# A change to a kernel

A Trainium2 kernel in Tile for eight cores. Each change is traced through the code before it is run; then its result is given, and at the end why.

## The inputs

From the reference program:

~~~python
kernel_name = 'mk_seq_preln_d1_jaxref_r4_d279df'
_drawn_inputs = setup_float32
def setup_float32(seed: int=0):
    np.random.seed(seed)
    _w = jnp.asarray
    def _L0_attn_setup():
        import jax, jax.numpy as jnp
        import numpy as np
        N_HEADS = 16
        def _rope_tables(C, d_head):
            i = jnp.arange(d_head // 2, dtype=jnp.float32)
            theta = jnp.power(10000.0, -2.0 * (i - 1.0) / d_head)
            ang = jnp.arange(C, dtype=jnp.float32)[:, None] * theta[None, :]
            return (jnp.cos(ang), jnp.sin(ang))
        def _rotate(t, cos, sin):
            te, to = (t[..., 0::2], t[..., 1::2])
            re = te * cos - to * sin
            ro = te * sin + to * cos
            return jnp.stack([re, ro], axis=-1).reshape(t.shape)
        key = jax.random.key(0)
        k1, k2, k3 = jax.random.split(key, 3)
        B, C, D = (2, 512, 256)
        x = jax.random.normal(k1, (B, C, D), dtype=jnp.float32)
        Wqkv = jax.random.normal(k2, (D, 3 * D), dtype=jnp.float32) * 0.02
        Wout = jax.random.normal(k3, (D, D), dtype=jnp.float32) * 0.02
        bout = jnp.zeros((D,), dtype=jnp.float32)
        return {'x': x, 'Wqkv': Wqkv, 'Wout': Wout, 'bout': bout}
    _L0_attn_in = _L0_attn_setup()
    def _L0_ffn_setup():
        import jax, jax.numpy as jnp
        import numpy as np
        D_MODEL = 256
        EXPERT_DIM = 128
        N_EXPERTS = 8
        TOP_K = 2
        def _sq_relu(h):
            return jnp.square(jax.nn.relu(h))
        key = jax.random.key(0)
        ks = jax.random.split(key, 6)
        s = 0.02
        x = jax.random.normal(ks[0], (2, 512, D_MODEL), dtype=jnp.float32)
        Ws1 = jax.random.normal(ks[1], (D_MODEL, EXPERT_DIM), dtype=jnp.float32) * s
        Ws2 = jax.random.normal(ks[2], (EXPERT_DIM, D_MODEL), dtype=jnp.float32) * s
        W1 = jax.random.normal(ks[3], (N_EXPERTS, D_MODEL, EXPERT_DIM), dtype=jnp.float32) * s
        W2 = jax.random.normal(ks[4], (N_EXPERTS, EXPERT_DIM, D_MODEL), dtype=jnp.float32) * s
        Wr = jax.random.normal(ks[5], (D_MODEL, N_EXPERTS), dtype=jnp.float32) * s
        return {'x': x, 'Ws1': Ws1, 'Ws2': Ws2, 'W1': W1, 'W2': W2, 'Wr': Wr}
    _L0_ffn_in = _L0_ffn_setup()
    _d = {'L0_attn_x': _L0_attn_in['x'], 'L0_attn_Wqkv': _L0_attn_in['Wqkv'], 'L0_attn_Wout': _L0_attn_in['Wout'], 'L0_attn_bout': _L0_attn_in['bout'], 'L0_ffn_Ws1': _L0_ffn_in['Ws1'], 'L0_ffn_Ws2': _L0_ffn_in['Ws2'], 'L0_ffn_W1': _L0_ffn_in['W1'], 'L0_ffn_W2': _L0_ffn_in['W2'], 'L0_ffn_Wr': _L0_ffn_in['Wr']}
    _x0 = _d['L0_attn_x']
    _d['L0_attn_x'] = jax.random.normal(jax.random.fold_in(jax.random.key(0), 1), (8, 1024, 256), dtype=_x0.dtype)
    del _x0
    return _d
def setup_float32(seed=0):
    import zlib
    import numpy as np
    out = dict(_drawn_inputs(seed))
    spreads = {'L0_attn_bout': (0.0, 0.1)}
    factors = {}
    for name, (base, spread) in spreads.items():
        noise = np.random.default_rng([zlib.crc32(name.encode()), seed]).standard_normal(out[name].shape)
        drawn = base * np.exp(spread * noise) if base else spread * noise
        out[name] = jnp.asarray(drawn.astype(out[name].dtype))
    for name, factor in factors.items():
        out[name] = (out[name] * factor).astype(out[name].dtype)
    return out
def setup_inputs():
    return {k: jnp.asarray(v).astype(jnp.bfloat16) for k, v in setup_float32(0).items()}
~~~

## The kernel

This version passes the check below.

~~~python
import ml_dtypes
import numpy as np
from concourse import mybir, bass
import concourse.tile as tile
AF = mybir.ActivationFunctionType
ALU = mybir.AluOpType
ET = mybir.EngineType
F32 = mybir.dt.float32
BF = mybir.dt.bfloat16
C, D, H, DH, E, F = 1024, 256, 16, 16, 8, 128
CORES = ("core_a", "core_b", "hbm")
CHUNKS = [(0, 2), (2, 2), (4, 2), (6, 1), (7, 1)]
STREAM = [(0, 0), (1, 0), (0, 1), (0, 2), (0, 3), (1, 1), (1, 2), (1, 3)] + [(c, g) for c in (2, 3, 4) for g in range(4)]
BIG = 1.0e30
EPS = 1e-5
def input_shard_spec():
    return {"L0_attn_x": (CORES, None, None)}
def _tables():
    i = np.arange(DH // 2, dtype=np.float32)
    theta = np.power(np.float32(10000.0), np.float32(-2.0) * (i - np.float32(1.0)) / np.float32(DH)).astype(np.float32)
    ang = (np.arange(C, dtype=np.float32)[:, None] * theta[None, :]).astype(np.float32)
    cos, sin = np.cos(ang.astype(np.float64)), np.sin(ang.astype(np.float64))
    cs = np.zeros((32, C), np.float32)
    for d in range(DH):
        cs[d] = cos[:, d // 2]
        cs[16 + d] = (-1.0 if d % 2 == 0 else 1.0) * sin[:, d // 2]
    cs = np.tile(cs, (4, 1))
    ident = np.eye(128, dtype=np.float32)
    perm = np.zeros((128, 128), np.float32)
    for b in range(4):
        for j in range(16):
            perm[32 * b + j, 32 * b + j] = 1.0
            perm[32 * b + (j ^ 1), 32 * b + 16 + j] = 1.0
    r = np.arange(128)
    dup = ((r[:, None] // 32 == r[None, :] // 32) & (r[:, None] % 16 == r[None, :] % 16)).astype(np.float32)
    sel = np.zeros((128, 8, 128), np.float32)
    for e in range(8):
        sel[e, e, :] = -BIG
    bf = ml_dtypes.bfloat16
    small = np.concatenate([ident, perm, dup], axis=1).astype(bf)
    return small, cs.astype(bf), sel.reshape(128, -1)[:8].astype(bf)
def _rounds(q0, nq):
    segs = [("d", kt, q0, nq) for kt in range(8)]
    segs += [("n", kt, max(q0, kt), q0 + nq - max(q0, kt)) for kt in reversed(range(q0 + nq))]
    rounds, cur, used = [], [], 0
    for s in segs:
        if used + s[3] > 4:
            rounds.append((cur, used * 128))
            cur, used = [], 0
        cur.append(s + (used * 128,))
        used += s[3]
    rounds.append((cur, used * 128))
    return rounds
def kernel(tc, ins, outs):
    nc = tc.nc
    out = outs[0]
    small_n, cs_n, sel_n = _tables()
    small_d = nc.inline_tensor(small_n)
    cs_d = nc.inline_tensor(cs_n)
    sel_d = nc.inline_tensor(sel_n)
    x_d = ins["L0_attn_x"]
    with (
        tc.tile_pool(name="const", bufs=1) as cp,
        tc.tile_pool(name="exps", bufs=16) as ep,
        tc.tile_pool(name="work", bufs=2) as wp,
        tc.tile_pool(name="dram", bufs=2, space=bass.MemoryType.DRAM) as dp_pool,
        tc.tile_pool(name="sc", bufs=3, space=bass.MemoryType.PSUM) as scp,
        tc.tile_pool(name="yb", bufs=1, space=bass.MemoryType.PSUM) as ybp,
        tc.tile_pool(name="ms", bufs=1, space=bass.MemoryType.PSUM) as msp,
        tc.manual_schedule(engines={ET.PE, ET.Activation, ET.DVE, ET.Pool}),
    ):
        x_sb = cp.tile([128, 8, D], BF, name="x_sb")
        xv = x_d[0].rearrange("(t p) d -> p t d", p=128)
        wqkv = cp.tile([128, 2, 3 * D], BF, name="wqkv")
        wv = ins["L0_attn_Wqkv"][:, :].rearrange("(k p) n -> p k n", p=128)
        small = cp.tile([128, 384], BF, name="small")
        cs = cp.tile([128, C], BF, name="cs")
        nc.sync.dma_start(out=x_sb[:, 0:2, :], in_=xv[:, 0:2, :])
        nc.scalar.dma_start(out=small[:], in_=small_d[:, :])
        nc.scalar.dma_start(out=wqkv[:], in_=wv)
        for t in range(1, 4):
            nc.sync.dma_start(out=x_sb[:, 2 * t:2 * t + 2, :], in_=xv[:, 2 * t:2 * t + 2, :])
        nc.sync.dma_start(out=cs[:], in_=cs_d[:, :])
        ident, perm, dup = small[:, 0:128], small[:, 128:256], small[:, 256:384]
        eps = cp.tile([128, 8], F32, name="eps")
        nc.vector.memset(eps[:], EPS)
        mhalf = cp.tile([128, 8], F32, name="mhalf")
        nc.vector.memset(mhalf[:], -0.5)
        warm = cp.tile([128, 8], F32, name="warm")
        nc.scalar.activation(warm[:], eps[:], AF.Exp)
        ones = cp.tile([1, 128], BF, name="ones")
        nc.vector.memset(ones[:], 1.0)
        pad1 = cp.tile([128, 64], BF, name="pad1")
        nc.vector.memset(pad1[:], 0.0)
        nc.vector.memset(pad1[:, 16:32], 1.0)
        nc.vector.memset(pad1[:, 48:64], 1.0)
        pad16 = cp.tile([128, 32], BF, name="pad16")
        nc.vector.memset(pad16[:], 1.0)
        warmp = cp.tile([128, 8], F32, name="warmp")
        nc.gpsimd.tensor_tensor(warmp[:, 0:1], eps[:, 0:1], mhalf[:, 0:1], op=ALU.pow)
        wz = cp.tile([128, 256], BF, name="wz")
        nc.vector.memset(wz[:], 0.5)
        cols = [0]
        fz = ybp.tile([128, 512], F32, name="ybt", tag="yb")
        def warm_up(n):
            for i in range(n):
                nc.tensor.matmul(fz[:, 0:256], wz[:, 0:128], wz[:], start=True, stop=True)
        def keep_warm(yb, n):
            for i in range(n):
                nc.tensor.matmul(yb[0:32, 256:512], wz[:, 0:32], wz[:], start=False, stop=True, skip_group_check=True)
        def mm4(o, w, rhs, start, stop):
            cols[0] += rhs.shape[-1]
            for r in range(4):
                nc.tensor.matmul(o[32 * r:32 * r + 32], w[:, 32 * r:32 * r + 32], rhs, start=start, stop=stop)
        def rstd_of(mv, n):
            ve = wp.tile([128, 8], F32, name="ve")
            nc.vector.tensor_scalar(ve[:, :n], mv[:, :n, 1], EPS, None, op0=ALU.add)
            rs = wp.tile([128, 8], F32, name="rs", bufs=4)
            nc.gpsimd.tensor_tensor(rs[:, :n], ve[:, :n], mhalf[:, :n], op=ALU.pow)
            return rs
        def stats(src, n):
            st = wp.tile([128, 2, 6], F32, name="st")
            mv = wp.tile([128, 2, 2], F32, name="mv", bufs=4)
            for j in range(n):
                nc.vector.bn_stats(st[:, j, :], src[:, j, :])
            for j in range(n):
                nc.vector.bn_aggr(mv[:, j, :], st[:, j, :])
            return mv, rstd_of(mv, n)
        def norm(src, n, mr=None, second=None):
            mv, rs = mr or stats(src, n)
            xn = wp.tile([128, 2, D], BF, name="xn", bufs=3)
            for j in range(n):
                (second if second is not None and j else nc.vector).tensor_scalar(xn[:, j, :], src[:, j, :], mv[:, j, 0:1], rs[:, j:j + 1], op0=ALU.subtract, op1=ALU.mult)
            return xn
        rawq = cp.tile([128, 4, C], BF, name="rawq")
        rawk = cp.tile([128, 4, C], BF, name="rawk")
        raws = (rawq, rawk)
        qp = cp.tile([128, 4, C], BF, name="qp")
        kp = cp.tile([128, 4, C], BF, name="kp")
        kd = cp.tile([128, 4, C], BF, name="kd")
        v = cp.tile([128, 8, H, 48], BF, name="v")
        xnT = cp.tile([128, 2, C], BF, name="xnT")
        kraw, qraw = rawk, rawq
        def misc():
            return msp.tile([128, 512], F32, name="mst", tag="ms")
        wqk = cp.tile([128, 2, 2, H, 32], BF, name="wqk")
        def prep_wqk():
            for s in range(2):
                for k in range(2):
                    src = wqkv[:, k, s * D + 64:(s + 1) * D].rearrange("p (h i two) -> p h i two", h=12, two=2)
                    dst = wqk[:, s, k, 4:].rearrange("p h (b i two) -> p h b i two", b=2, two=2)
                    nc.gpsimd.tensor_copy(dst[:, :, 0].rearrange("p h i two -> p h (i two)"), src.rearrange("p h i two -> p h (i two)"))
                    nc.gpsimd.tensor_copy(dst[:, :, 1, :, 0], src[:, :, :, 1])
                    nc.gpsimd.tensor_copy(dst[:, :, 1, :, 1], src[:, :, :, 0])
        def proj_mm(g, s, c0, n, ps):
            cols[0] += 2 * n
            for k in range(2):
                for r in range(4):
                    h = 4 * g + r
                    w = wqkv[:, k, s * D + h * 16:s * D + h * 16 + 32] if g == 0 else wqk[:, s, k, h, :]
                    nc.tensor.matmul(ps[32 * r:32 * r + 32, :n], w, xnT[:, k, c0:c0 + n], start=k == 0, stop=k == 1)
        def proj(g, s, hf):
            sl = slice(hf * 512, (hf + 1) * 512)
            ps = misc()
            proj_mm(g, s, hf * 512, 512, ps)
            nc.vector.tensor_copy(raws[s][:, g, sl], ps[:])
            if g:
                (nc.gpsimd if s else nc.vector).tensor_tensor((qp, kp)[s][:, g, sl], raws[s][:, g, sl], cs[:, sl], op=ALU.mult)
        def permute(g, s, c0, n):
            sl = slice(c0, c0 + n)
            ps = misc()
            mm4(ps[:, :n], perm, raws[s][:, g, sl], True, True)
            nc.vector.tensor_tensor((qp, kp)[s][:, g, sl], ps[:, :n], cs[:, sl], op=ALU.mult)
        def kdup(g, c0, n):
            sl = slice(c0, c0 + n)
            ps = misc()
            mm4(ps[:, :n], dup, kp[:, g, sl], True, True)
            nc.vector.tensor_copy(kd[:, g, sl], ps[:, :n])
        def vproj(t2):
            ps = misc()
            for j in range(2):
                t = t2 * 2 + j
                for k in range(2):
                    mm4(ps[:, j * 256:(j + 1) * 256], xnT[:, k, t * 128:(t + 1) * 128], wqkv[:, k, 2 * D:], k == 0, k == 1)
            nc.vector.tensor_copy(v[:, t2 * 2:t2 * 2 + 2, :, 16:32], ps[:].rearrange("p (t h d) -> p t h d", t=2, h=H))
        mr, xns = {}, {}
        def qstats(t):
            mr[t] = stats(x_sb[:, 2 * t:2 * t + 2, :], 2)
        def qnorm(t):
            xns[t] = norm(x_sb[:, 2 * t:2 * t + 2, :], 2, mr[t])
        def qT(t):
            xn = xns[t]
            tp = misc()
            tp = tp[:].bitcast(BF).rearrange("p (k t) -> p k t", k=4)
            for j in range(2):
                for k in range(2):
                    nc.tensor.transpose(tp[:, k, j * 128:(j + 1) * 128], xn[:, j, k * 128:(k + 1) * 128], ident)
            if t:
                nc.vector.tensor_copy(xnT[:, :, t * 256:(t + 1) * 256], tp[:, 0:2, :])
            else:
                nc.vector.tensor_copy(xnT[:, 0, 0:256], tp[:, 0, :])
                nc.scalar.copy(xnT[:, 1, 0:256], tp[:, 1, :])
        def qP(t):
            sl = slice(t * 256, (t + 1) * 256)
            if t == 0:
                ps = scp.tile([128, 2, 512], F32, name="sct", tag="sc")
                proj_mm(0, 0, 0, 256, ps[:, 0, :])
                nc.scalar.copy(rawq[:, 0, sl], ps[:, 0, 0:256])
                ps2 = scp.tile([128, 2, 512], F32, name="sct", tag="sc")
                proj_mm(0, 1, 0, 256, ps2[:, 0, :])
                nc.vector.tensor_copy(rawk[:, 0, sl], ps2[:, 0, 0:256])
            else:
                ps = ybp.tile([128, 512], F32, name="ybt", tag="yb") if t < 3 else misc()
                proj_mm(0, 1, t * 256, 256, ps[:, 256:512])
                nc.vector.tensor_copy(rawk[:, 0, sl], ps[:, 256:512])
                if t == 1:
                    proj_mm(0, 0, t * 256, 256, ps[:, 0:256])
                    nc.vector.tensor_copy(rawq[:, 0, sl], ps[:, 0:256])
        qstats(0)
        qstats(1)
        qnorm(0)
        warm_up(20)
        qT(0)
        qnorm(1)
        qstats(2)
        warm_up(3)
        qP(0)
        qT(1)
        warm_up(3)
        qnorm(2)
        wout = cp.tile([128, 2, 4, D], BF, name="wout")
        bout = cp.tile([1, D], BF, name="bout")
        w1 = cp.tile([128, 9, 2, F], BF, name="w1")
        w2 = cp.tile([128, 9, D], BF, name="w2")
        wr = cp.tile([128, 2, E], BF, name="wr")
        sel = cp.tile([8, 8, F], BF, name="sel")
        def late_loads():
            for r, j in [(r, j) for r in range(4) for j in range(2)]:
                nc.sync.dma_start(out=wout[32 * r + 16 * j:32 * r + 16 * j + 16, j, :, :], in_=ins["L0_attn_Wout"][:, :].rearrange("(g q p) n -> q p g n", g=4, q=4)[r])
            nc.sync.dma_start(out=boutb[:], in_=ins["L0_attn_bout"][:].rearrange("(a n) -> a n", a=1).partition_broadcast(128))
            nc.sync.dma_start(out=bout[:], in_=ins["L0_attn_bout"][:].rearrange("(a n) -> a n", a=1))
            nc.sync.dma_start(out=wr[:], in_=ins["L0_ffn_Wr"][:, :].rearrange("(k p) e -> p k e", p=128))
            nc.sync.dma_start(out=sel[:], in_=sel_d[:, :].rearrange("p (e f) -> p e f", e=8))
            nc.sync.dma_start(out=w1[:, 0], in_=ins["L0_ffn_Ws1"][:, :].rearrange("(k p) f -> p k f", p=128))
            for e in range(8):
                nc.sync.dma_start(out=w1[:, 1 + e], in_=ins["L0_ffn_W1"][e].rearrange("(k p) f -> p k f", p=128))
            nc.sync.dma_start(out=w2[:, 0], in_=ins["L0_ffn_Ws2"][:, :])
            nc.sync.dma_start(out=w2[:, 1:], in_=ins["L0_ffn_W2"][:, :, :].rearrange("e p d -> p e d"))
        xb = cp.tile([128, 7, D], F32, name="xb")
        boutb = cp.tile([128, D], BF, name="boutb")
        def add_bias(t):
            nc.gpsimd.tensor_tensor(xb[:, t, :], x_sb[:, t, :], boutb[:], op=ALU.add)
        def memsets():
            nc.gpsimd.memset(v[:, :, :, 0:16], 0.0)
            nc.gpsimd.memset(v[:, :, :, 32:48], 0.0)
            nc.gpsimd.memset(wout[:], 0.0)
            prep_wqk()
            late_loads()
        P = lambda *a: lambda: proj(*a)
        jobs = [
            [lambda: qP(1), lambda: qstats(3), lambda: qT(2), lambda: qnorm(3)],
            [lambda: qP(2), lambda: qT(3), memsets],
            [lambda: qP(3)],
            [lambda: permute(0, 1, 0, 512)],
            [lambda: permute(0, 0, 0, 512)],
            [lambda: kdup(0, 0, 512)],
            [lambda: vproj(0)],
            [lambda: vproj(1)],
            [P(1, 1, 0)],
            [P(1, 0, 0)],
            [P(1, 1, 1)],
            [lambda: kdup(1, 0, 512)],
        ]
        for g in (2, 3):
            jobs += [[P(g, 1, 0)], [P(g, 0, 0)], [P(g, 1, 1)], [lambda g=g: kdup(g, 0, 512)]]
        jobs += [[P(0, 0, 1)], [lambda: permute(0, 0, 512, 512)], [lambda: permute(0, 1, 512, 512)], [lambda: kdup(0, 512, 512)]]
        for g in range(1, 4):
            jobs += [[P(g, 0, 1)], [lambda g=g: kdup(g, 512, 512)]]
        jobs += [[lambda: vproj(2)], [lambda: vproj(3)]]
        for t in range(7):
            jobs[22 + t].insert(0, lambda t=t: add_bias(t))
        yn = cp.tile([128, 5, 4, 128], BF, name="yn")
        def scores(g, rnd):
            segs, used = rnd
            sc = [scp.tile([128, 2, 512], F32, name="sct", tag="sc") for _ in range(2)]
            for kind, kt, qt, n, c0 in segs:
                for r in range(4):
                    if kind == "d":
                        ks, qs, p = kraw, qraw, slice(32 * r, 32 * r + 16)
                    else:
                        ks, qs, p = kd, qp, slice(32 * r, 32 * r + 32)
                    nc.tensor.matmul(sc[r // 2][:, r % 2, c0:c0 + n * 128], ks[p, g, kt * 128:(kt + 1) * 128], qs[p, g, qt * 128:(qt + n) * 128], start=True, stop=True)
            ets = []
            for i in range(2):
                et = ep.tile([128, 2, 512], BF, name="et", tag="et")
                nc.scalar.activation(et[:, :, :used], sc[i][:, :, :used], AF.Exp, scale=0.25)
                for kind, kt, qt, n, c0 in segs:
                    if kind == "n" and kt == qt:
                        a = et[:, :, c0:c0 + 128]
                        nc.gpsimd.affine_select(out=a, in_=a, pattern=[[0, 2], [1, 128]], compare_op=ALU.is_ge, fill=0.0, base=0, channel_multiplier=-1)
                ets.append(et)
            return ets
        seen = set()
        dq, chain, late, live = [], [], [], []
        def fill():
            if jobs:
                for j in jobs.pop(0):
                    j()
        def accumulate(c, g, rnd, ets, yb, last):
            q0, nq = CHUNKS[c]
            segs, used = rnd
            parts = [(kind, kt, qt + i - q0, c0 + i * 128) for kind, kt, qt, n, c0 in segs for i in range(n)]
            for m, (kind, kt, j, c0) in enumerate(parts):
                for r in range(4):
                    rhs = ets[r // 2][:, r % 2, c0:c0 + 128]
                    a = 16 - 16 * j
                    if kind == "d":
                        lhs = (pad1[:, 32:64] if j else pad1[:, 16:48]) if nq == 2 else pad16[:]
                    else:
                        lhs = v[:, kt, 4 * g + r, a:a + 32]
                    st = (c, g, r) not in seen
                    seen.add((c, g, r))
                    o0 = 128 if kind == "d" else 0
                    nc.tensor.matmul(yb[32 * r:32 * r + 32, o0:o0 + 128], lhs, rhs, start=st, stop=last and m == len(parts) - 1, skip_group_check=True)
        recs = {}
        def early_rec(c, g, yb):
            recs[c, g] = wp.tile([128, 128], F32, name="rec")
            dq.append(lambda: nc.vector.reciprocal(recs[c, g][:], yb[:, 128:256]))
        def finish(c, g, yb):
            if (c, g) in recs:
                while dq:
                    dq.pop(0)()
                nc.vector.tensor_tensor(yn[:, c, g, :], yb[:, 0:128], recs[c, g][:], op=ALU.mult)
                return
            ys = wp.tile([128, 256], F32, name="ys")
            rec = wp.tile([128, 128], F32, name="rec0")
            nc.vector.tensor_copy(ys[:], yb[:, 0:256])
            def norm_part():
                nc.vector.reciprocal(rec[:], ys[:, 128:256])
                nc.vector.tensor_tensor(yn[:, c, g, :], ys[:, 0:128], rec[:], op=ALU.mult)
            dq.append(norm_part)
        def post(c):
            q0, nq = CHUNKS[c]
            tail = c == len(CHUNKS) - 1
            S = {}
            n = nq * 128
            def j_wout(j):
                if j == 0:
                    S["x1"] = wp.tile([128, 2, D], F32, name="x1")
                ps = misc()
                for g in range(4):
                    mm4(ps[:, 0:256], yn[:, c, g, :], wout[:, j, g, :], g == 0, g == 3)
                nc.vector.tensor_tensor(S["x1"][:, j, :], ps[:, 0:256], xb[:, q0 + j, :], op=ALU.add)
                if j == nq - 1:
                    S["mr"] = stats(S["x1"], nq)
            def j_xn():
                S["xn"] = norm(S["x1"], nq, S["mr"])
            def j_xT():
                S["xT"] = wp.tile([128, 2, 256], BF, name="xT")
                ps = misc()[:].bitcast(BF).rearrange("p (k t) -> p k t", k=4)
                for j in range(nq):
                    for k in range(2):
                        nc.tensor.transpose(ps[:, k, j * 128:(j + 1) * 128], S["xn"][:, j, k * 128:(k + 1) * 128], ident)
                nc.vector.tensor_copy(S["xT"][:, :, :n], ps[:, 0:2, :n])
            def j_route():
                ps = misc()
                for j in range(nq):
                    for k in range(2):
                        nc.tensor.matmul(ps[:, j * 8:(j + 1) * 8], S["xT"][:, k, j * 128:(j + 1) * 128], wr[:, k, :], start=k == 0, stop=k == 1)
                lg = wp.tile([128, 2, 8], F32, name="lg")
                nc.vector.tensor_copy(lg[:, :nq, :].rearrange("p a b -> p (a b)"), ps[:, :nq * 8])
                mx = wp.tile([128, 2, 8], F32, name="mx")
                dd = wp.tile([128, 2], F32, name="dd")
                ee = wp.tile([128, 2], F32, name="ee")
                np1 = wp.tile([128, 2], F32, name="np1")
                nm = wp.tile([128, 2, 9], BF, name="sm")
                nc.gpsimd.memset(nm[:, :, 0:1], 1.0)
                for j in range(nq):
                    nc.vector.max(mx[:, j, :], lg[:, j, :])
                nc.vector.tensor_tensor(dd[:, :nq], mx[:, :nq, 1], mx[:, :nq, 0], op=ALU.subtract)
                nc.scalar.activation(ee[:, :nq], dd[:, :nq], AF.Exp)
                S["rt"] = lg, mx, ee, np1, nm
            def j_nm():
                lg, mx, ee, np1, nm = S["rt"]
                nc.vector.tensor_scalar(np1[:, :nq], ee[:, :nq], 1.0, 1.0, op0=ALU.add, op1=ALU.is_le)
                for j in range(nq):
                    nc.vector.tensor_scalar(nm[:, j, 1:9], lg[:, j, :], mx[:, j, 0:1], np1[:, j:j + 1], op0=ALU.is_ge, op1=ALU.mult)
                S["nm"] = nm
            def j_mask():
                ps = misc()[:].bitcast(BF)
                for j in range(nq):
                    nc.tensor.transpose(ps[0:9, j * 128:(j + 1) * 128], S["nm"][:, j, :], ident)
                mT = wp.tile([9, 256], BF, name="mT9")
                nc.vector.tensor_copy(mT[:, :n], ps[0:9, :n])
                md = dp_pool.tile([9, n], BF, name="md")
                nc.sync.dma_start(out=md[:, :], in_=mT[:, :n])
                S["mb"] = wp.tile([128, 9, 256], BF, name="mb")
                nc.sync.dma_start(out=S["mb"][:, :, :n], in_=md[:, :].rearrange("e t -> (e t)").rearrange("(a n) -> a n", a=1).partition_broadcast(128).rearrange("p a (e t) -> p (a e) t", e=9))
            def j_up(e0):
                if e0 == 0:
                    S["h"] = wp.tile([128, 9, 256], BF, name="h")
                ps = misc()
                ne = min(1 if nq == 2 else 4, 9 - e0)
                for i in range(ne):
                    for k in range(2):
                        mm4(ps[:, i * n:(i + 1) * n], w1[:, e0 + i, k, :], S["xT"][:, k, :n], k == 0, k == 1)
                r = wp.tile([128, 512], BF, name="r")
                rv = r[:, :ne * n].rearrange("p (e t) -> p e t", e=ne)
                nc.vector.scalar_tensor_tensor(rv, ps[:, :ne * n].rearrange("p (e t) -> p e t", e=ne), 0.0, S["mb"][:, e0:e0 + ne, :n], op0=ALU.max, op1=ALU.mult)
                (nc.vector if c == 3 else nc.gpsimd).tensor_tensor(S["h"][:, e0:e0 + ne, :n], rv, rv, op=ALU.mult)
            def j_down(j, part):
                if j == 0 and part == 0:
                    S["o"] = cp.tile([128, nq, D], BF, name=f"o{q0}")
                ps = misc()
                es = ((0, 1, 2, 3, 4), (5, 6, 7, 8))[part]
                for e in es:
                    mm4(ps[:, 0:256], S["h"][:, e, j * 128:(j + 1) * 128], w2[:, e, :], e == es[0], e == es[-1])
                dst = S["o"] if part else S["x1"]
                nc.vector.tensor_tensor(dst[:, j, :], ps[:, 0:256], S["x1"][:, j, :], op=ALU.add)
            def j_send():
                ev = cp.tile([128, 8, nq, D], BF, name=f"ev{q0}")
                with tc.collective(replica_groups=[list(range(8))], shared_outs=[ev[:]], sems=1) as cc:
                    (recv,) = cc.sems
                    inc = cc.remote_dma_broadcast_einops(ev[:].rearrange("p r t d -> p r (t d)"), S["o"][:].rearrange("p t d -> p (t d)"), remote_sem=recv, repeat="R p f -> S p R f")
                    cc.wait_inc(recv, inc, acquire=[ev[:]])
                ov = out.rearrange("r (t p) d -> p r t d", p=128)
                for j in range(nq):
                    if tail:
                        nc.sync.dma_start(out=ov[:, 0:4, q0 + j, :], in_=ev[:, 0:4, j, :])
                        nc.scalar.dma_start(out=ov[:, 4:8, q0 + j, :], in_=ev[:, 4:8, j, :])
                    else:
                        nc.sync.dma_start(out=ov[:, :, q0 + j, :], in_=ev[:, :, j, :])
            def j_tail_wout_a():
                S["ps"] = ps = scp.tile([128, 2, 512], F32, name="sct", tag="sc")[:, 0, :]
                nc.tensor.matmul(ps[:, 0:256], ident, x_sb[:, q0, :], start=True, stop=False)
                nc.tensor.matmul(ps[:, 0:256], ones[0:1, :], bout[:, :], start=False, stop=False)
                for g in range(3):
                    nc.tensor.matmul(ps[:, 0:256], yn[:, c, g, :], wout[:, 0, g, :], start=False, stop=False)
            def j_tail():
                x1 = S["ps"][:, 0:256]
                nc.tensor.matmul(x1, yn[:, c, 3, :], wout[:, 0, 3, :], start=False, stop=True)
                st = wp.tile([128, 2, 6], F32, name="st")
                mv = wp.tile([128, 2, 2], F32, name="mv", bufs=4)
                nc.vector.bn_stats(st[:, 0, :], x1)
                nc.vector.bn_aggr(mv[:, 0, :], st[:, 0, :])
                xc = wp.tile([128, 2, D], BF, name="xn", bufs=3)
                nc.vector.tensor_scalar(xc[:, 0, :], x1, mv[:, 0, 0:1], None, op0=ALU.subtract)
                rs = rstd_of(mv, 1)
                fill()
                tpt = ybp.tile([128, 512], F32, name="ybt", tag="yb")
                tp = tpt[:].bitcast(BF)
                for k in range(2):
                    nc.tensor.transpose(tp[:, k * 128:(k + 1) * 128], xc[:, 0, k * 128:(k + 1) * 128], ident)
                xT = wp.tile([128, 2, 256], BF, name="xT")
                nc.vector.tensor_copy(xT[:, :, 0:128], tp[:, 0:256].rearrange("p (k t) -> p k t", k=2))
                fill()
                r2 = wp.tile([128, 2], F32, name="r2")
                nc.vector.tensor_tensor(r2[:, 0:1], rs[:, 0:1], rs[:, 0:1], op=ALU.mult)
                lpt = ybp.tile([128, 512], F32, name="ybt", tag="yb")
                lp = lpt[:, 0:8]
                for k in range(2):
                    nc.tensor.matmul(lp, xT[:, k, 0:128], wr[:, k, :], start=k == 0, stop=k == 1)
                mx = wp.tile([128, 2, 8], F32, name="mx")
                dd = wp.tile([128, 2], F32, name="dd")
                ee = wp.tile([128, 2], F32, name="ee")
                np1 = wp.tile([128, 2], F32, name="np1")
                nm = wp.tile([128, 2, 8], BF, name="nm")
                nc.vector.max(mx[:, 0, :], lp)
                nc.vector.tensor_scalar(dd[:, 0:1], mx[:, 0, 1:2], mx[:, 0, 0:1], rs[:, 0:1], op0=ALU.subtract, op1=ALU.mult)
                nc.scalar.activation(ee[:, 0:1], dd[:, 0:1], AF.Exp)
                nc.vector.tensor_scalar(np1[:, 0:1], ee[:, 0:1], 1.0, 1.0, op0=ALU.add, op1=ALU.is_gt)
                nc.vector.tensor_scalar(nm[:, 0, :], lp, mx[:, 0, 0:1], np1[:, 0:1], op0=ALU.is_lt, op1=ALU.max)
                hps = [scp.tile([128, 2, 512], F32, name="sct", tag="sc") for _ in range(2)]
                hps.append(msp.tile([128, 512], F32, name="mst", tag="ms"))
                hp = [hps[0][:, 0, :], hps[1][:, 0, :], hps[2][:, 0:128]]
                def up(e):
                    o = hp[e // 4][:, (e % 4) * 128:(e % 4 + 1) * 128]
                    for k in range(2):
                        nc.tensor.matmul(o, w1[:, e, k, :], xT[:, k, :128], start=k == 0 and e % 4 == 0, stop=e == 0 and k == 1, skip_group_check=True)
                def mask(e):
                    o = hp[e // 4][:, (e % 4) * 128:(e % 4 + 1) * 128]
                    nc.tensor.matmul(o, sel[:, e - 1, :], mT[:, :128], start=False, stop=True, skip_group_check=True)
                for e in (8, 0, 1, 2, 3, 4):
                    up(e)
                mp = hps[2][:, 256:512].bitcast(BF)
                nc.tensor.transpose(mp[0:8, 0:128], nm[:, 0, :], ident)
                mT = wp.tile([8, 256], BF, name="mT")
                nc.vector.tensor_copy(mT[:, :128], mp[0:8, :128])
                for e in (5, 6, 7):
                    up(e)
                for e in range(1, 9):
                    mask(e)
                r0 = wp.tile([128, 512], BF, name="r")
                r1 = wp.tile([128, 512], BF, name="r")
                r8 = wp.tile([128, 128], BF, name="r8", bufs=1)
                h0 = wp.tile([128, 4, 128], BF, name="h0", bufs=1)
                h1 = wp.tile([128, 4, 128], BF, name="h1", bufs=1)
                h8 = wp.tile([128, 1, 128], BF, name="h8", bufs=1)
                nc.scalar.activation(r0[:], hps[0][:, 0, :], AF.Relu)
                nc.scalar.activation(r1[:], hps[1][:, 0, :], AF.Relu)
                nc.scalar.activation(r8[:], hp[2], AF.Relu)
                nc.vector.tensor_tensor(h0[:].rearrange("p e t -> p (e t)"), r0[:], r0[:], op=ALU.mult)
                nc.vector.tensor_tensor(h1[:].rearrange("p e t -> p (e t)"), r1[:], r1[:], op=ALU.mult)
                nc.vector.tensor_tensor(h8[:, 0, :], r8[:], r8[:], op=ALU.mult)
                dp = ybp.tile([128, 512], F32, name="ybt", tag="yb")
                for e in range(9):
                    nc.tensor.matmul(dp[:, 0:256], (h0, h1, h8)[e // 4][:, e % 4, :], w2[:, e, :], start=e == 0, stop=e == 8)
                S["o"] = cp.tile([128, nq, D], BF, name=f"o{q0}")
                x1s = wp.tile([128, 256], F32, name="x1s")
                nc.scalar.copy(x1s[:], x1)
                nc.vector.scalar_tensor_tensor(S["o"][:, 0, :], dp[:, 0:256], r2[:, 0:1], x1s[:], op0=ALU.mult, op1=ALU.add)
                while jobs:
                    fill()
                while late:
                    late.pop()()
                j_send()
            if tail:
                return j_tail_wout_a, j_tail
            ws = [lambda e=e: j_up(e) for e in range(0, 9, 1 if nq == 2 else 4)]
            ws += [lambda j=j, p=p: j_down(j, p) for j in range(nq) for p in range(2)]
            if c == 3:
                late.append(j_send)
            else:
                ws += [j_send]
            gap = [None] if c < 2 else []
            if c == 2:
                ws = [lambda: (j_up(0), j_up(1)), lambda: (j_up(2), j_up(3))] + ws[4:]
            return [lambda j=j: j_wout(j) for j in range(nq)] + gap + [j_xn, j_xT, j_route] + gap + [j_nm, j_mask, None] + gap + [lambda: jobs.extend([w] for w in ws)]
        avseq = []
        for c, g in STREAM:
            rs = _rounds(*CHUNKS[c])
            for i, rnd in enumerate(rs):
                avseq.append((c, g, i, rnd, i == 0, i == len(rs) - 1))
        first = [a for a in avseq if a[1] == 0 and a[0] < 2]
        dens = [a for a in first if a[2] < 4]
        scseq = dens + [a for a in first if a not in dens] + [a for a in avseq if a not in first]
        ybs, done = {}, {}
        LAST = len(CHUNKS) - 1
        tail_jobs = post(LAST)
        def drain():
            c, g, i, rnd, fst, last = avseq.pop(0)
            if fst:
                ybs[c, g] = ybp.tile([128, 512], F32, name="ybt", tag="yb")
            accumulate(c, g, rnd, done[c, g, i][1], ybs[c, g], last)
            cols[0] += rnd[1]
            live[:] = [] if last else [ybs[c, g]]
            if (c, g) == (LAST, 3) and i == 2 * CHUNKS[c][1] - 1:
                early_rec(c, g, ybs[c, g])
            if last:
                finish(c, g, ybs[c, g])
                if g == 3 and c < LAST:
                    dq.append(lambda: chain.extend(post(c)))
        def ready(n):
            return avseq and avseq[0][:3] in done and done[avseq[0][:3]][0] <= n - 2
        def step(mid):
            todo = list(jobs.pop(0)) if jobs else []
            for j in todo[:-1]:
                j()
            link = chain.pop(0) if chain else None
            if link:
                link()
            mid()
            for j in todo[-1:]:
                j()
        for n, (c, g, i, rnd, fst, last) in enumerate(scseq):
            final = n == len(scseq) - 1
            if final:
                while avseq[0][:2] != (LAST, 3) or avseq[0][2] < 2:
                    drain()
                while dq:
                    dq.pop(0)()
            done[c, g, i] = (n, scores(g, rnd))
            step(lambda: ready(n) and not final and drain())
            if late and not jobs and not chain and n >= len(scseq) - 2:
                late.pop()()
            if ready(n - 1):
                drain()
            if live:
                need = 1700 * rnd[1] // 512 - cols[0]
                if need > 0:
                    keep_warm(live[0], min(6, (need + 255) // 256))
                cols[0] = max(0, -need) // 2
            else:
                cols[0] -= 1700 * rnd[1] // 512
            if dq:
                dq.pop(0)()
        while chain:
            step(lambda: avseq and drain())
        while dq:
            dq.pop(0)()
        if late and not jobs:
            late.pop()()
        tail_jobs[0]()
        while avseq:
            drain()
            while dq:
                dq.pop(0)()
        tail_jobs[1]()
~~~

## The check

Each version is built for the chip and then run in the instruction-level simulator with its race detector on. The run must end, and the outputs must be finite and agree with the reference within bounds. A version can fail by a data race, a semaphore race, a deadlock, NaN or inf, wrong values, a read of memory that it has not written, or a refusal by the build. The simulator fills memory that was never written with NaN and refuses most reads of bytes that still belong to an earlier tile. Tile gives a tile its slot at its first write; tiles of one tag take their slots in the order in which the code first writes them, while other ready work may be reordered; a deadlock over slots is found when the kernel is built.

## Change 1, to the kernel above

~~~diff
--- before.py
+++ after.py
@@ -448,6 +448,7 @@
                 rs = rstd_of(mv, 1)
                 fill()
                 tpt = ybp.tile([128, 512], F32, name="ybt", tag="yb")
+                keep_warm(tpt, 8)
                 tp = tpt[:].bitcast(BF)
                 for k in range(2):
                     nc.tensor.transpose(tp[:, k * 128:(k + 1) * 128], xc[:, 0, k * 128:(k + 1) * 128], ident)
@@ -458,6 +459,9 @@
                 nc.vector.tensor_tensor(r2[:, 0:1], rs[:, 0:1], rs[:, 0:1], op=ALU.mult)
                 lpt = ybp.tile([128, 512], F32, name="ybt", tag="yb")
                 lp = lpt[:, 0:8]
+                hps = [scp.tile([128, 2, 512], F32, name="sct", tag="sc") for _ in range(2)]
+                hps.append(msp.tile([128, 512], F32, name="mst", tag="ms"))
+                keep_warm(hps[2], 3)
                 for k in range(2):
                     nc.tensor.matmul(lp, xT[:, k, 0:128], wr[:, k, :], start=k == 0, stop=k == 1)
                 mx = wp.tile([128, 2, 8], F32, name="mx")
@@ -470,8 +474,6 @@
                 nc.scalar.activation(ee[:, 0:1], dd[:, 0:1], AF.Exp)
                 nc.vector.tensor_scalar(np1[:, 0:1], ee[:, 0:1], 1.0, 1.0, op0=ALU.add, op1=ALU.is_gt)
                 nc.vector.tensor_scalar(nm[:, 0, :], lp, mx[:, 0, 0:1], np1[:, 0:1], op0=ALU.is_lt, op1=ALU.max)
-                hps = [scp.tile([128, 2, 512], F32, name="sct", tag="sc") for _ in range(2)]
-                hps.append(msp.tile([128, 512], F32, name="mst", tag="ms"))
                 hp = [hps[0][:, 0, :], hps[1][:, 0, :], hps[2][:, 0:128]]
                 def up(e):
                     o = hp[e // 4][:, (e % 4) * 128:(e % 4 + 1) * 128]
@@ -480,14 +482,14 @@
                 def mask(e):
                     o = hp[e // 4][:, (e % 4) * 128:(e % 4 + 1) * 128]
                     nc.tensor.matmul(o, sel[:, e - 1, :], mT[:, :128], start=False, stop=True, skip_group_check=True)
-                for e in (8, 0, 1, 2, 3, 4):
+                for e in (8, 0, 1, 2, 3, 4, 5, 6, 7):
                     up(e)
-                mp = hps[2][:, 256:512].bitcast(BF)
+                keep_warm(hps[2], 2)
+                mpt = ybp.tile([128, 512], F32, name="ybt", tag="yb")
+                mp = mpt[:].bitcast(BF)
                 nc.tensor.transpose(mp[0:8, 0:128], nm[:, 0, :], ident)
                 mT = wp.tile([8, 256], BF, name="mT")
                 nc.vector.tensor_copy(mT[:, :128], mp[0:8, :128])
-                for e in (5, 6, 7):
-                    up(e)
                 for e in range(1, 9):
                     mask(e)
                 r0 = wp.tile([128, 512], BF, name="r")
@@ -503,6 +505,7 @@
                 nc.vector.tensor_tensor(h1[:].rearrange("p e t -> p (e t)"), r1[:], r1[:], op=ALU.mult)
                 nc.vector.tensor_tensor(h8[:, 0, :], r8[:], r8[:], op=ALU.mult)
                 dp = ybp.tile([128, 512], F32, name="ybt", tag="yb")
+                keep_warm(dp, 6)
                 for e in range(9):
                     nc.tensor.matmul(dp[:, 0:256], (h0, h1, h8)[e // 4][:, e % 4, :], w2[:, e, :], start=e == 0, stop=e == 8)
                 S["o"] = cp.tile([128, nq, D], BF, name=f"o{q0}")
~~~

### Trace

1. Hunks in order.
 - `keep_warm(tpt, 8)`: PE writes to the tag "yb" bank, rows 0:32, fp32 columns 256:512, ahead of the transposes.
 - `hps` moves above the router matmuls, and `keep_warm(hps[2], 3)` becomes the first write of that "ms" tile.
 - The old `hps` lines go.
 - `up` runs 8,0..7 in one loop; `keep_warm(hps[2], 2)` follows; the mask transpose moves from `hps[2]` to a new "yb" tile `mpt`.
 - `keep_warm(dp, 6)` comes before the down matmuls, again on "yb".

2. What one call does: `nc.tensor.matmul(yb[0:32, 256:512], wz[:, 0:32], wz[:], start=False, ...)`. The operands are bf16 from SBUF, the output is 256 fp32 columns inside one 2 KiB bank, and nobody reads it. The form is legal. With `start=False`, the Trainium skill's PSUM page says each column adds where its written-bit is set and overwrites where it is clear. An add reads the old bytes. In the old code the call went only to `live[0]`, after `accumulate` had issued `start=st` for r=0, which cleared quadrant 0 of the bank. The three new first-write calls have no such start inside their own tile, so the bits left by the previous tile in the slot decide.

3. `keep_warm(hps[2], 3)`: which "ms" tile came before? Chunk 3 has `nq` 1, so its chain has 8 links, then five jobs: up 0, up 4, up 8, down 0, down 1. The round totals are 4*(5+6+7+4+4)=104. With a drain lag of 3, (3,3) round 3 is scored at n=87 and drained at 90; `dq` extends the chain at 91, the links run at 92..99, and the jobs start at 100. The last "ms" tile is `j_down` part 1: its `start` at e=5 clears the bank in all quadrants and it writes 0:256 only. Columns 256:512 are clear, so the first trip overwrites and the next two add to their own tile's bytes. If a job slipped into a `fill()`, the last would still be `j_down`. Clean.

4. `keep_warm(hps[2], 2)` follows `up(8)`, whose `start=k == 0 and e % 4 == 0` clears the bank; it overwrites 256:512 and leaves 0:128 and its bits for `mask(8)`. Nothing is lost there.

5. Slots: "yb" has one buffer, in order tpt, lpt, mpt, dp. `lpt` is last read by the `nm` instruction, which the transpose needs anyway; `mpt` is last read by the `mT` copy, which the masks already await before `keep_warm(dp, 6)`. "sc" still holds `S["ps"]` plus two. No cycle appears on the in-order PE queue.

6. `keep_warm(dp, 6)`: in the bank before it, `lp`'s k=0 `start` cleared quadrant 0, and then only columns 0:8 and `mpt`'s first 64 words were touched. Columns 256:512 are clear, so it overwrites. `e == 0` then starts columns 0:256 afresh.

7. `keep_warm(tpt, 8)`: what bits did (4,3)'s yb leave in 256:512? Its first drain clears quadrant 0; `accumulate` writes columns 0:256 only. So the question is whether the old `keep_warm(live[0], ...)` ran on it. Trip n=102: (4,2) round 3 is last, `live` is empty, and `cols[0] -= 1700` leaves about 768-1700=-932. Trip n=103: the drains of (4,3) rounds 0 and 1 set `live` and add 1024, and down 0 adds 5*256=1280, so cols=1372, need=328, and 2 calls hit (4,3)'s yb. Bits of 256:512 in quadrant 0 are now set.

8. Does anything clear them before `tpt`? Rounds 2 and 3 use `start=False`, since (4,3,r) is in `seen`. `j_tail_wout_a` and the g=3 matmul write an "sc" bank. The `fill()` calls have no job but down 1, and `misc` is another bank. The transposes into `tpt` would clear the bank, but stand after the eight calls. So the first trip adds to the finished (4,3) tile's warm-up sums: a read of bytes that `tpt` has not written.

9. Weighing: the values would be harmless, as 256:512 of `tpt` is never consumed. Yet the check refuses a read of bytes still belonging to an earlier tile and follows written-bits, and here the bits are set on the fixed PE order. The remaining doubt is whether the simulator counts an accumulate as such a read. The forecast is a stale read at the first matmul of `keep_warm(tpt, 8)`.

Verdict before the run: it reads memory that it has not written, or goes out of bounds (chance of passing: 30 in 100).

### Result

The version read memory that it had not written, or went out of bounds.

~~~text
concourse.bass_interp.WorkerFailure: Worker process crashed during simulation: 1 (exit code 1), 2 (exit code 1), 4 (exit code 1), 5 (exit code 1), 6 (exit code 1)
Worker 1 raised RuntimeError: Attempt to read data for psum tensor ybt_5427 (id: 332) accessed memory that's potentially conflicting with
- ybt_5277 (line 546, id: 326)
(The other workers' errors are in this exception's `raised`, and on stderr.)
~~~

## Trying a fix

Steps 7 and 8 found this fault. Line 546 is the `ybp.tile` in `drain`, so `ybt_5277` is (4,3)'s tile and `ybt_5427` is likely `tpt`. The repair must make warm-up calls on fresh tiles overwrite, while those on `live[0]` and after `up(8)` still clear nothing.

~~~diff
--- before.py
+++ after.py
@@ -106,7 +106,7 @@
             for i in range(n):
                 nc.tensor.matmul(fz[:, 0:256], wz[:, 0:128], wz[:], start=True, stop=True)
-        def keep_warm(yb, n):
+        def keep_warm(yb, n, fresh=False):
             for i in range(n):
-                nc.tensor.matmul(yb[0:32, 256:512], wz[:, 0:32], wz[:], start=False, stop=True, skip_group_check=True)
+                nc.tensor.matmul(yb[0:32, 256:512], wz[:, 0:32], wz[:], start=fresh, stop=True, skip_group_check=True)
         def mm4(o, w, rhs, start, stop):
             cols[0] += rhs.shape[-1]
@@ -449,5 +449,5 @@
                 fill()
                 tpt = ybp.tile([128, 512], F32, name="ybt", tag="yb")
-                keep_warm(tpt, 8)
+                keep_warm(tpt, 8, True)
                 tp = tpt[:].bitcast(BF)
                 for k in range(2):
@@ -462,5 +462,5 @@
                 hps = [scp.tile([128, 2, 512], F32, name="sct", tag="sc") for _ in range(2)]
                 hps.append(msp.tile([128, 512], F32, name="mst", tag="ms"))
-                keep_warm(hps[2], 3)
+                keep_warm(hps[2], 3, True)
                 for k in range(2):
                     nc.tensor.matmul(lp, xT[:, k, 0:128], wr[:, k, :], start=k == 0, stop=k == 1)
@@ -506,5 +506,5 @@
                 nc.vector.tensor_tensor(h8[:, 0, :], r8[:], r8[:], op=ALU.mult)
                 dp = ybp.tile([128, 512], F32, name="ybt", tag="yb")
-                keep_warm(dp, 6)
+                keep_warm(dp, 6, True)
                 for e in range(9):
                     nc.tensor.matmul(dp[:, 0:256], (h0, h1, h8)[e // 4][:, e % 4, :], w2[:, e, :], start=e == 0, stop=e == 8)
~~~

With `start=True`, each call on `tpt`, on `hps[2]` before `up(8)` and on `dp` overwrites columns 256:512 and reads no old bytes. The cleared bits cover quadrant 0 of banks that hold no sum yet, and the later transposes, `up(8)` and `e == 0` issue their own start. Slots and call counts stay the same. The small remaining risk is a fault in the moved `mpt` transpose, which the crash came too early to show. Chance of passing: 90 in 100.

The patched version passed the check.

The patched version passed, in the simulator and not on a chip. The run confirms that a start on the calls into `tpt` removes the refused read, and that the moved `mpt` transpose and the slot order hold. The patch cures the fault, keeps every added warm-up call and gives up nothing of the change. The starts on `hps[2]` and `dp` were not tested alone, so neither is shown to be needed.

## Why change 1 failed

The deciding rule is the one on the Trainium skill's PSUM page: a matmul without `first_mm` adds where the written-bit is set and overwrites where it is clear. The refusal of a read of an earlier tile's bytes comes from the check's description. Before the change, `keep_warm` went only to `live[0]`, behind the `start=st` of `accumulate`. The tile named in the message, `ybt_5427`, is `tpt`: it is the tile that follows (4,3)'s in the one "yb" slot, and its eight calls rewrite columns 256:512 before any later "yb" tile could meet (4,3)'s bytes there.

On a chip the unpatched add would occur too, but on finite sums in columns that no instruction consumes: the transposes fill only fp32 columns 0:128 and clear the bits. By the code, only the checker objects.

The trace in hindsight. The forecast of the trace was right. Step 7 decided it, and its counts hold on recount: 104 rounds, cols -932, then 1372 with need 328 and 2 calls. Step 8, on the other possible clears, holds too.

The result settles the doubt left in step 9: the simulator treats an accumulating matmul as a read of the old bytes. Steps 3 and 6, which found `keep_warm(hps[2], 3)` and `keep_warm(dp, 6)` clean, stand on the code, but no run shows them alone: the failing run stopped at an earlier tile, and the patched version gives both calls a start too.

To carry over. When a matmul with `start=False` writes a reused PSUM slot before any start of its own tile, trace which columns of that bank have had their written-bits set by earlier tiles since the last start in the same quadrants, because there the matmul adds to an old tile's bytes.
